# A change to a kernel

A Trainium2 kernel in raw Bass. Each change is traced through the code before it is run; then its result is given, and at the end why.

## The inputs

From the reference program:

~~~python
kernel_name = 'mk_macaron_d1_jaxref_r4_aebc8a'
_drawn_inputs = setup_inputs
def setup_inputs(seed: int=0):
    np.random.seed(seed)
    _w = jnp.asarray
    def _L0_attn_setup():
        import jax, jax.numpy as jnp
        import numpy as np
        NUM_HEADS = 16
        LN_EPS = 1e-05
        FEAT_EPS = 0.0001
        key = jax.random.key(seed)
        ks = jax.random.split(key, 4)
        B, L, D = (2, 512, 256)
        scale = 0.02
        return {'x': jax.random.normal(ks[0], (B, L, D), dtype=jnp.float32), 'Wqkv': jax.random.normal(ks[1], (3 * D, D), dtype=jnp.float32) * scale, 'bqkv': jnp.zeros((3 * D,), dtype=jnp.float32), 'Wout': jax.random.normal(ks[2], (D, D), dtype=jnp.float32) * scale, 'bout': jnp.zeros((D,), dtype=jnp.float32), 'gamma': jnp.ones((D,), dtype=jnp.float32), 'beta': jnp.zeros((D,), dtype=jnp.float32)}
    _L0_attn_in = _L0_attn_setup()
    def _L0_ffn_setup():
        import jax, jax.numpy as jnp
        import numpy as np
        BLOCK = 16
        _GRID = jnp.array([0.0, 0.5, 1.0, 1.5, 2.0, 3.0, 4.0, 6.0], dtype=jnp.float32)
        _MID = jnp.array([0.25, 0.75, 1.25, 1.75, 2.5, 3.5, 5.0], dtype=jnp.float32)
        def fp4_quant_dequant(x):
            shape = x.shape
            xb = x.reshape(shape[:-1] + (shape[-1] // BLOCK, BLOCK))
            scale = jnp.max(jnp.abs(xb), axis=-1, keepdims=True) / 6.0
            scale = jnp.maximum(scale, jnp.float32(1e-12))
            xn = xb / scale
            idx = jnp.searchsorted(_MID, jnp.abs(xn))
            q = _GRID[idx] * jnp.sign(xn) * scale
            return q.reshape(shape)
        def fp4_linear(x, w):
            xq = fp4_quant_dequant(x)
            wq = fp4_quant_dequant(w)
            return jnp.einsum('bsk,nk->bsn', xq, wq)
        key = jax.random.key(seed)
        k1, k2, k3, k4 = jax.random.split(key, 4)
        H, I = (256, 704)
        x = jax.random.normal(k1, (4, 1024, H), dtype=jnp.float32)
        w_gate = jax.random.normal(k2, (I, H), dtype=jnp.float32) * 0.02
        w_up = jax.random.normal(k3, (I, H), dtype=jnp.float32) * 0.02
        w_down = jax.random.normal(k4, (H, I), dtype=jnp.float32) * 0.02
        return {'x': x, 'w_gate': w_gate, 'w_up': w_up, 'w_down': w_down}
    _L0_ffn_in = _L0_ffn_setup()
    _d = {'L0_attn_x': _L0_attn_in['x'], 'L0_attn_Wqkv': _L0_attn_in['Wqkv'], 'L0_attn_bqkv': _L0_attn_in['bqkv'], 'L0_attn_Wout': _L0_attn_in['Wout'], 'L0_attn_bout': _L0_attn_in['bout'], 'L0_attn_gamma': _L0_attn_in['gamma'], 'L0_attn_beta': _L0_attn_in['beta'], 'L0_ffn_w_gate': _L0_ffn_in['w_gate'], 'L0_ffn_w_up': _L0_ffn_in['w_up'], 'L0_ffn_w_down': _L0_ffn_in['w_down']}
    _x0 = _d['L0_attn_x']
    _d['L0_attn_x'] = jax.random.normal(jax.random.fold_in(jax.random.key(seed), 1), (16, 1024, 256), dtype=_x0.dtype)
    del _x0
    return _d
def setup_inputs(seed=0):
    import zlib
    import numpy as np
    out = dict(_drawn_inputs(seed))
    spreads = {'L0_attn_bqkv': (0.0, 0.1),
     'L0_attn_bout': (0.0, 0.1),
     'L0_attn_gamma': (1.0, 0.2),
     'L0_attn_beta': (0.0, 0.1)}
    factors = {'L0_ffn_w_gate': 3.281, 'L0_ffn_w_up': 3.259, 'L0_ffn_w_down': 3.286}
    for name, (base, spread) in spreads.items():
        noise = np.random.default_rng([zlib.crc32(name.encode()), seed]).standard_normal(out[name].shape)
        drawn = base * np.exp(spread * noise) if base else spread * noise
        out[name] = jnp.asarray(drawn.astype(out[name].dtype))
    for name, factor in factors.items():
        out[name] = (out[name] * factor).astype(out[name].dtype)
    return out
~~~

## The kernel

This version passes the check below. Parts that the changes do not touch are left out, as marked.

~~~python
from contextlib import ExitStack
from dataclasses import dataclass
from typing import Callable
import math
import concourse.bass as bass
from concourse import mybir
F32 = mybir.dt.float32
F16 = mybir.dt.float16
BF16 = mybir.dt.bfloat16
I16 = mybir.dt.int16
I32 = mybir.dt.int32
ALU = mybir.AluOpType
ACT = mybir.ActivationFunctionType
AXX = mybir.AxisListType.X
RMAX = bass.bass_isa.ReduceOp.max
P = 128
D = 256
DC = D // P
INNER = 704
WP = 88
WT = INNER // WP
BLK = 16
XB = D // BLK
HB = INNER // BLK
HEADS, E = 16, 16
LN_EPS = 1e-5
FEAT_EPS = 1e-4
# ... lines 28 to 44 left out
def column(ap, t):
    return ap[:, bass.ds(t, 1)]
def valid(t, n):
    return not isinstance(t, int) or 0 <= t < n
# ... lines 49 to 57 left out
def stages(eng, N, ffn_0, attn, ffn_1, ffn_ahead=6, between=None):
    first, ahead = 6, 4
# ... lines 60 to 78 left out
def macaron(nc, x, wqkv, bqkv, wout, bout, gamma, beta, wg, wu, wd, out):
    B, L, _ = x.shape
    N = B * L // P
# ... lines 82 to 84 left out
    with ExitStack() as whole:
        def sem(name):
            return whole.enter_context(nc.semaphore(name))
        def sbuf(name, shape, dt=F32, scope=whole):
            return scope.enter_context(nc.sbuf_tensor(name, shape, dt))
        x_sb = sbuf("x_sb", [P, N, D])
        wgu_hi = sbuf("wgu_hi", [P, DC, 2 * INNER], F16)
        wgu_lo = sbuf("wgu_lo", [P, DC, 2 * INNER], F16)
        wd_hi = sbuf("wd_hi", [P, HLC, D], F16)
        wd_lo = sbuf("wd_lo", [P, HIC, D], F16)
# ... lines 95 to 101 stand in the diff
        A = attention_constants(sbuf, N)
        area = (nc.sbuf_base + 31) // 32 * 32
        sbuf("stage_area", [P, (nc.sbuf_usable_end - nc.sbuf_base) // 4 - 16])
# ... lines 105 to 107 left out
        attn_added = sem("attn_added")
# ... lines 109 to 155 left out
def prepare_ffn(nc, sem, scratch, wg, wu, wd, wgu_hi, wgu_lo, wd_hi, wd_lo, unscale, ident, ident16, minus_half, eps, minus_one, offsets):
    NG = WT * XB
    ND = DC * HB
    with ExitStack() as scope:
        names = ("gate", "up", "down")
        rows = (WP, WP, P)
        nblk = (NG, NG, ND)
        taken = 0
        def sb(shape, dt=F32):
            nonlocal taken
            cols = math.prod(shape[1:]) * (1 if dt == F32 else 0.5)
            first, taken = taken, taken + -(-int(cols) // 8) * 8
            part = scratch[0:shape[0], first:first + int(cols)]
            return part if dt == F32 else part.bitcast(dt)
        raw = [sb([r, b * BLK]) for r, b in zip(rows, nblk)]
        scale = [sb([r, b]) for r, b in zip(rows, nblk)]
# ... lines 172 to 180 left out
        ps = scope.enter_context(nc.psum_tensor("ps_prep", [P, 4, 1024], F16))
        loaded = [sem(f"w_loaded_{n}") for n in names]
# ... lines 183 to 210 left out
        def vector(dve):
            n_step = 0
            def then(ins):
                nonlocal n_step
                n_step += 1
                ins.then_inc(step, 1)
                dve.wait_ge(step, n_step)
# ... lines 218 to 286 left out
X_AHEAD = 4
W = INNER + D
# ... lines 289 to 301 left out
def ffn(nc, S, T, at, N, half, x_sb, x_t, out_t, wgu_hi, wgu_lo, wd_hi, wd_lo, unscale, minus_half, eps, minus_one, offsets,
        x_loaded, attn_added, stored):
    base, round_base = half * N, half * (N + X_AHEAD)
    with ExitStack() as scope:
        place = FFN_PLACES[half]
        def sb(name, shape, dt=F32):
            return at(f"ffn{half}_{name}", place[name], shape, dt)
        def pair(name, shape, dt=F32):
            return [at(f"ffn{half}_{name}{j}", place[name][j], shape, dt) for j in range(2)]
        def psum(name, shape, dt=F32):
            return scope.enter_context(nc.psum_tensor(f"ffn{half}_{name}", shape, dt))
        scaled_x, squares = sb("scaled_x", [P, D], BF16), pair("squares", [P, D], BF16)
        neg_mean, var = pair("neg_mean", [P, 1]), pair("var", [P, 1])
        rstd, shift = pair("rstd", [P, 1]), pair("shift", [P, 1])
        silu = sb("silu", [P, INNER])
        hx = pair("hx", [P, W])
        scale = pair("scale", [P, W // BLK])
        y = sb("y", [P, W])
        quarter = sb("quarter", [P, W], I16)
        odd = sb("odd", [P, W], F16)
# ... lines 322 to 327 left out
        x_hl = pair("x_hl", [P, 2 * D], F16)
# ... lines 329 to 340 left out
        def ready(eng, name, t, k=1, per=1):
            eng.wait_ge(S[name], (t + base) * per + k)
        def freed(eng, name, t, bufs, per=1):
            before = t + base - bufs + 1
            if not (isinstance(before, int) and before <= 0):
                eng.wait_ge(S[name], before * per)
# ... lines 347 to 353 left out
        def round_freed(eng, name, r, bufs):
            before = r + X_AHEAD + round_base - bufs + 1
# ... lines 356 to 366 left out
                sp.sem_inc(S["turn"], 1)
# ... lines 368 to 375 left out
                sp.sem_inc(S["turn"], 1)
                freed(sp, "up_done", tx, 2)
                sp.sem_inc(S["turn"], 1)
# ... lines 379 to 381 left out
                sp.sem_inc(S["turn"], 1)
                freed(sp, "down_done", th, 2)
                sp.sem_inc(S["turn"], 1)
# ... lines 385 to 387 left out
                sp.sem_inc(S["turn"], 1)
                sp.dma_start(out_t[to], x_sb[:, to, :]).then_inc(stored, 16)
        def vector_step(dve, i, par):
            oth = 1 - par
            th, tx, ta = i, i + X_AHEAD, i - 4
# ... lines 393 to 408 left out
                nc.vector.tensor_scalar(scale[par][:, at], amax[:, at], 1.0 / (6.0 * HALF_MIN), MIN_SCALE / HALF_MIN, ALU.mult, ALU.max).then_inc(S["scale"], 1)
# ... lines 410 to 445 left out
        def gpsimd_step(pool, i, par):
            th, tx, ts = i - 2, i + 2, i + 5
            oth = 1 - par
            if valid(ts, N):
                ready(pool, "var", ts)
# ... lines 451 to 457 stand in the diff
                round_ready(pool, "q", i - 2)
                ready(pool, "x_scale_lo", tx)
                turned_before(pool, "xT", tx, par)
                nc.gpsimd.tensor_tensor(blocks(x_hl[par][:, 0:D]), blocks(q[par][:, INNER:]), over_block(x_scale_hi[par][:], XB), ALU.mult)
            if valid(ts, N):
                nc.gpsimd.tensor_scalar(shift[oth][:], neg_mean[oth][:], 16.0, rstd[oth][:], ALU.mult, ALU.mult).then_inc(S["shift"], 1)
# ... lines 464 to 470 left out
                nc.gpsimd.tensor_tensor(blocks(h_hl[par][:, INNER:]), blocks(q[par][:, 0:INNER]), over_block(h_scale_lo[par][:], HB), ALU.mult).then_inc(S["h_split"], 1)
        def scalar_step(act, i, par):
            oth = 1 - par
            tg, ts, tm, tn = i, i - 1, i + 6, i + 5
# ... lines 475 to 509 left out
            if back:
                round_ready(act, "quarter", i - 1)
                round_freed(act, "q", i - 1, 1)
                nc.scalar.activation(odd[:, back], quarter[:, back], ACT.Identity, bias=offsets[:, 1:2], scale=HALF_MIN / 4.0).then_inc(S["odd"], 1)
            if valid(tn, N):
                nc.scalar.activation(hx[oth][:, INNER:], x_sb[:, tn, :], ACT.Identity, bias=shift[oth][:], scale=rstd[oth][:]).then_inc(S["xn"], 1)
# ... lines 516 to 522 stand in the diff
                freed(pe, "silu", tg, 2)
                freed(pe, "h", tg, 2)
                terms = [(c, wgu_hi, c % DC) for c in range(2 * DC)] + [(c, wgu_lo, c) for c in range(DC)]
                for s, (a, b) in enumerate(GU_SLICES):
                    for n, (c, w, k) in enumerate(terms):
                        last = nc.tensor.matmul(ps_gu[par][:, a:b], xT[par][:, c, :], w[:, k, a:b], start=(n == 0), stop=(n == len(terms) - 1))
# ... lines 529 to 531 left out
            if valid(td, N):
# ... lines 533 to 537 left out
                for n, (c, w) in enumerate(terms):
                    last = nc.tensor.matmul(ps_down[:, 0:D], hT[par][:, c, :], w[:, c, :], start=(n == 0), stop=(n == len(terms) - 1))
                last.then_inc(S["down_done"], 1)
        return Programs(sync_step, None, vector_step, gpsimd_step, scalar_step, tensor_step)
# ... lines 542 to 548 stand in the diff
QT = 3 * DC
@dataclass
class Constants:
    w_hi: object
    w_lo: object
    unscale: object
    o_scale: object
    one: object
    rows: object
    causal: object
    diag: object
    even: object
# ... lines 561 to 567 stand in the diff
    keep: object
# ... lines 569 to 586 stand in the diff
        def pair(name, shape, dt=F32):
            return [at(f"attn_{name}{j}", ATTN_PLACES[name][j], shape, dt) for j in range(2)]
# ... lines 589 to 596 stand in the diff
        xT = pair("xT", [P, 2 * DC, P], F16)
        expo = pair("expo", [P, 2 * DC, P])
        q_feat = pair("q_feat", [P, DC, P])
        q_rows = pair("q_rows", [P, DC, 2, P])
        k_eo = pair("k_eo", [P, DC, 2, 2, SUB])
        k_nat = sb("k_nat", [P, D])
# ... lines 603 to 624 stand in the diff
        def freed(eng, name, t, bufs, per=1):
            before = t - bufs + 1
            if not (isinstance(before, int) and before <= 0):
                eng.wait_ge(S[name], before * per)
        def last_turned(eng, name):
            for even_odd in ("_even", "_odd"):
                eng.wait_ge(F[name + even_odd], N * 8)
        def half(s):
# ... lines 633 to 643 stand in the diff
            eng.wait_ge(S[name + ("_even", "_odd")[par]], (t - par) * 8 + 16)
        def turned_before(eng, name, t, par):
            if not (isinstance(t, int) and t < 2):
                turned(eng, name, t - 2, par)
        def sync_step(sp, i, par):
# ... lines 649 to 652 left out
                sp.sem_inc(S["turn"], 1)
                freed(sp, "num_done", tv, 2)
                sp.sem_inc(S["turn"], 1)
# ... lines 656 to 660 left out
                sp.sem_inc(S["turn"], 1)
                freed(sp, "v_done", tx, 2)
                sp.sem_inc(S["turn"], 1)
                sp.dma_start_transpose(xT[oth][:], x_hl[oth][:]).then_inc(S["xT" + even_odd], 16)
            if valid(to, N):
                ready(sp, "o_split", to)
                sp.sem_inc(S["turn"], 1)
                freed(sp, "proj_done", to, 2)
                sp.sem_inc(S["turn"], 1)
                sp.dma_start_transpose(oT[oth][:], o_hl[oth][:]).then_inc(S["oT" + even_odd], 16)
        def vector_step(dve, i, par):
            oth = 1 - par
            ts, tf, tm, tz, ta = i + 4, i + 1, i - 1, i - 3, i - 4
# ... lines 674 to 680 stand in the diff
                    dve.wait_ge(S["consts"], CONSTS)
                dve.wait_ge(F["added"], ts + 1)
                freed(dve, "stats", ts, 1)
                freed(dve, "shift", ts, 2)
                nc.vector.bn_stats(bn6[:], x_sb[:, ts, :]).then_inc(S["sums"], 1)
            if valid(tz, N):
                ready(dve, "z_sums", tz)
            if valid(ts, N):
# ... lines 689 to 721 stand in the diff
                                        causal[:].unsqueeze(1).to_broadcast([P, 4 * PAIRS, SUB]), ALU.mult).then_inc(S["masked"], 1)
            if valid(i, N):
                ready(dve, "kv_done", i)
# ... lines 725 to 734 stand in the diff
            if isinstance(i, int) and i == -2:
                pool.wait_ge(F["q"], N + X_AHEAD)
                for j in range(2):
                    nc.gpsimd.memset(v_nat[j][:], 1.0).then_inc(set_up, 1)
                    nc.gpsimd.memset(v_eo[j][:], 0.0).then_inc(set_up, 1)
            if isinstance(i, int) and i == 1:
                last_turned(pool, "hT")
                nc.gpsimd.memset(before[0][:], 0.0).then_inc(set_up, 1)
                pool.wait_ge(set_up, 5)
# ... lines 744 to 786 stand in the diff
            if valid(to, N):
                ready(pool, "o_hi", to)
                nc.gpsimd.tensor_tensor(o_hl[oth][:, D:], o[:], o_hl[oth][:, 0:D], ALU.subtract).then_inc(S["o_split"], 1)
# ... lines 790 to 801 stand in the diff
                nc.scalar.activation(q_feat[par][:], expo[par][:, 0:DC, :], ACT.Identity, bias=feat_eps[:]).then_inc(S["q_feat"], 1)
                for j in range(2):
                    last = nc.scalar.activation(q_rows[par][:, :, j, :], expo[par][:, 0:DC, :], ACT.Identity, bias=of_pair_eps[:, j:j + 1], scale=of_pair[:, j:j + 1])
                last.then_inc(S["q_rows"], 1)
            if valid(tf, N):
# ... lines 807 to 810 left out
                freed(act, "q_rows", tf, 2)
                freed(act, "k_odd", tf, 2)
                freed(act, "kT_done", tf, 2)
# ... lines 814 to 819 stand in the diff
                freed(act, "kv_done", tf, 2)
                if not (isinstance(tf, int) and tf < 2):
                    placed(act, tf - 2, oth)
                nc.scalar.activation(v_nat[oth][:].rearrange("p a j w -> p (a j) w")[:, :, 0:E], blocks(ps_v), ACT.Copy, scale=unscale[:, 0:1]).then_inc(S["v_nat"], 1)
# ... lines 824 to 830 stand in the diff
            if valid(to, N):
                ready(act, "o_ready", to)
                turned_before(act, "oT", to, oth)
                nc.scalar.activation(o_hl[oth][:, 0:D], o[:], ACT.Copy).then_inc(S["o_hi"], 1)
        def three_terms(aT):
            return [(aT[:, c], w, c % DC) for c, w in [(c, A.w_hi) for c in range(2 * DC)] + [(c, A.w_lo) for c in range(DC)]]
# ... lines 837 to 848 stand in the diff
                    pe.wait_ge(S["w_turned"], 32)
                    pe.wait_ge(F["h"], N)
                turned(pe, "xT", tf, oth)
                freed(pe, "feat", tf, 1)
                terms = three_terms(xT[oth])
                for col in range(2 * DC):
# ... lines 855 to 863 stand in the diff
            if valid(tn, N):
                if isinstance(tn, int) and tn == 0:
                    pe.wait_ge(F["added"], N)
                ready(pe, "mid", tn)
                if not (isinstance(tn, int) and tn == 0):
                    pe.wait_ge(S["before"], tn)
                ready(pe, "q_feat", tn)
# ... lines 871 to 908 stand in the diff
                freed(pe, "z_gamma", to, 1)
                nc.tensor.matmul(ps_z[:, 0:D], ones3[:], bout3[:], start=True, stop=False)
                terms = three_terms(oT[par])
                for n, (aT, w, k) in enumerate(terms):
# ... lines 913 to 921 stand in the diff
        cols = math.prod(shape[1:]) * (1 if dt == F32 else 0.5)
        first, taken = taken, taken + -(-int(cols) // 8) * 8
        part = scratch[0:shape[0], first:first + int(cols)]
        return part if dt == F32 else part.bitcast(dt)
    raw_all, hi, lo = sb([P, (QT + DC) * D]), sb([P, (QT + DC) * D], F16), sb([P, (QT + DC) * D], F16)
    raw = raw_all.rearrange("p (t k) -> p t k", k=D)
    top, gtop, pow2, up2 = [sb([P, 2]) for _ in range(4)]
    o_up, o_down, z_up = [sb([P, 1]) for _ in range(3)]
    bias = sb([P, QT])
# ... lines 931 to 934 left out
    step, top_ready, gtop_ready, scaled, split = sem("qkv_step"), sem("qkv_top"), sem("qkv_gtop"), sem("qkv_scaled"), sem("qkv_split")
    loaded, filled, chosen, done = sem("attn_w_loaded"), sem("attn_filled"), sem("attn_chosen"), S["consts"]
# ... lines 937 to 947 stand in the diff
            sp.dma_start(raw[j * E:(j + 1) * E, 2 * DC:QT, :], wqkv[pair_of].rearrange("(a e) k -> e a k", a=2)).then_inc(loaded, 16)
            sp.dma_start(bias[j * E:(j + 1) * E, 2 * DC:QT], bqkv[pair_of].rearrange("(a e) -> e a", a=2), allow_slow_non_contiguous=True).then_inc(loaded, 16)
        for j, v in enumerate((bout, gamma, beta)):
            sp.dma_start(rows[:, j, :], v.unsqueeze(0).to_broadcast([P, D])).then_inc(loaded, 16)
    def turn(sp):
# ... lines 953 to 956 left out
    def gpsimd(pool):
        nc.gpsimd.memset(causal_all, 1.0).then_inc(filled, 1)
        nc.gpsimd.memset(diag[:], 1.0).then_inc(filled, 1)
        nc.gpsimd.memset(keep[:], 1.0).then_inc(filled, 1)
        nc.gpsimd.memset(A.feat_eps[:], FEAT_EPS).then_inc(done, 1)
# ... lines 962 to 967 stand in the diff
        nc.gpsimd.affine_select(out=diag[:], in_=diag[:], compare_op=ALU.is_ge, fill=0.0, base=0,
                                pattern=[[0, DC], [-E, 2 * PAIRS]], channel_multiplier=1).then_inc(chosen, 1)
# ... lines 970 to 983 left out
    def vector(dve):
        n_step = 0
        def then(ins):
            nonlocal n_step
            n_step += 1
            ins.then_inc(step, 1)
            dve.wait_ge(step, n_step)
        dve.wait_ge(with_bias, 2)
        for w, at in enumerate(parts):
            last = nc.vector.tensor_reduce(top[:, w:w + 1], raw_all[:, at], AXX, ALU.max, apply_absolute_value=True)
        last.then_inc(top_ready, 1)
        dve.wait_ge(causal_ready, 1)
        for a in range(2):
            at = slice(a * SUB, (a + 1) * SUB)
            nc.vector.tensor_copy(A.causal[at], causal_all[at, at]).then_inc(done, 1)
# ... lines 999 to 1004 stand in the diff
        dve.wait_ge(even_ready, 1)
        nc.vector.tensor_scalar(A.odd[:], A.even[:], -1.0, 1.0, ALU.mult, ALU.add).then_inc(done, 1)
# ... lines 1007 to 1016 left out
        then(nc.vector.reciprocal(o_up, o_down))
        then(nc.vector.tensor_scalar(unscale[:, 0:1], pow2[:, 0:1], 1.0 / WS, None, ALU.mult))
# ... lines 1019 to 1027 stand in the diff
            then(nc.vector.tensor_copy(part3[k], spare))
            then(nc.vector.tensor_tensor(spare, spare, part3[k], ALU.subtract))
        then(nc.vector.tensor_scalar(rest, part3[0], ident[0:3, 0:1], None, ALU.mult))
# ... lines 1031 to 1051 left out
~~~

## The check

Each version is built for the chip and then run in the instruction-level simulator with its race detector on. The run must end, and the outputs must be finite and agree with the reference within bounds. A version can fail by a data race, a semaphore race, a deadlock, NaN or inf, wrong values, a read of memory that it has not written, or a refusal by the build. The simulator fills memory that was never written with NaN and refuses most reads of bytes that still belong to an earlier tile.

## Change 1, to the kernel above

~~~diff
--- before.py
+++ after.py
@@ -95,7 +95,7 @@
         unscale = sbuf("unscale", [P, 4])
         ident = sbuf("ident", [P, P])
         ident16 = sbuf("ident16", [P, P], F16)
-        minus_half = sbuf("minus_half", [P, 1])
+        minus_half = sbuf("minus_half", [P, 2])
         eps = sbuf("eps", [P, 1])
         minus_one = sbuf("minus_one", [P, 1])
         offsets = sbuf("offsets", [P, 2])
@@ -451,7 +451,7 @@
                 freed(pool, "xn", ts, 2)
                 nc.gpsimd.tensor_tensor(rstd[oth][:], var[oth][:], eps[:], ALU.add).then_inc(S["var_eps"], 1)
                 ready(pool, "var_eps", ts)
-                nc.gpsimd.tensor_tensor(rstd[oth][:], rstd[oth][:], minus_half[:], ALU.pow).then_inc(S["rstd"], 1)
+                nc.gpsimd.tensor_tensor(rstd[oth][:], rstd[oth][:], minus_half[:, 0:1], ALU.pow).then_inc(S["rstd"], 1)
             if valid(ts, N):
                 ready(pool, "rstd", ts)
             if valid(tx, N):
@@ -516,7 +516,7 @@
         def tensor_step(pe, i, par):
             tg, td = i, i - 4
             if valid(tg, N):
-                if half == 1 and isinstance(tg, int) and tg == 1:
+                if half == 1 and isinstance(tg, int) and tg == 0:
                     pe.wait_ge(T["kv_first"], N)
                     pe.wait_ge(T["o_ready"], N)
                 turned(pe, "xT", tg, par)
@@ -542,7 +542,7 @@
 ATTN_SEMS = ("sums", "stats", "var", "rstd", "shift", "xn", "x_hi", "x_split", "turn", "xT_even", "xT_odd", "qk_done", "relu", "exp", "feat", "k_even", "k_odd",
              "q_feat", "q_rows", "v_done", "v_nat", "v_eo_even", "v_eo_odd", "kT_done", "k_nat", "scores_done", "masked", "kv_done", "kv_first", "kv_second",
              "mid", "before", "num_done", "den", "rden", "o_ready", "o_hi", "o_split", "oT_even", "oT_odd", "proj_done",
-             "z_sums", "z_stats", "z_var", "z_rstd", "z_gamma", "x_beta", "consts", "w_turned")
+             "z_sums", "z_stats", "z_gamma", "x_beta", "consts", "w_turned")
 SUB = P // 2
 PAIRS = P // (2 * E)
 VW = E + 1
@@ -561,7 +561,8 @@
     odd: object
     of_pair: object
     of_pair_eps: object
-    z_eps: object
+    eps2: object
+    own: object
     ones3: object
     bout3: object
     feat_eps: object
@@ -569,18 +570,18 @@
 def attention_constants(sbuf, N):
     def sb(name, shape, dt=F32):
         return sbuf("attn_" + name, shape, dt)
-    return Constants(sb("w_hi", [P, QT + DC, DC, P], F16), sb("w_lo", [P, QT + DC, DC, P], F16), sb("unscale", [P, 2]), sb("o_scale", [P, 2]), sb("one", [P, 1]),
+    return Constants(sb("w_hi", [P, QT + DC, DC, P], F16), sb("w_lo", [P, QT + DC, DC, P], F16), sb("unscale", [P, 2]), sb("o_scale", [P, 3]), sb("one", [P, 1]),
                      sb("rows", [P, 3, D]), sb("causal", [P, SUB]), sb("diag", [P, DC, 2 * PAIRS]), sb("even", [P, 1]), sb("odd", [P, 1]),
-                     sb("of_pair", [P, 2]), sb("of_pair_eps", [P, 2]), sb("z_eps", [P, 1]), sb("ones3", [P, P], BF16), sb("bout3", [P, D], BF16),
+                     sb("of_pair", [P, 2]), sb("of_pair_eps", [P, 2]), sb("eps2", [P, 2]), sb("own", [P, DC, PAIRS]), sb("ones3", [P, P], BF16), sb("bout3", [P, D], BF16),
                      sb("feat_eps", [P, 1]), sb("keep", [P, N]))
-ATTN_PLACES = {"o": 0, "oT": (1024, 2048), "o_hl": (3072, 4096), "mid": (5632, 6720), "before": (7808, 8896), "first": 9984, "second": 11264, "k_nat": 12352, "zg": 13376,
+ATTN_PLACES = {"o": 0, "oT": (1024, 2048), "o_hl": (3072, 4096), "mid": (5632, 6176), "before": (6720, 7264), "first": 7808, "second": 11264, "k_nat": 12352, "zg": 13376,
                "k_eo": (15104, 17152), "scores": 19200, "v_nat": (23296, 24384), "v_eo": (25472, 27648), "q_feat": (29824, 30848), "q_rows": (31872, 33920),
                "expo": (35968, 38016), "xT": (40064, 41088), "x_hl": (42112, 43136), "xn": 44160,
-               "bn6": 45184, "z_bn6": 45216, "mv": (45248, 45280), "z_mv": (45312, 45344), "rstd": (45376, 45408), "shift": (45440, 45472), "z_rstd": (45504, 45536),
+               "bn6": 45184, "z_bn6": 45216, "mv": (45248, 45280), "rstd": (45376, 45408), "shift": (45440, 45472),
                "den": 45568, "rden": 45632}
 def attention(nc, S, at, N, x_sb, A, ident, minus_half, eps, F, attn_added, set_up):
-    unscale, o_scale, one, rows, causal, diag, even, odd, of_pair, of_pair_eps, z_eps, ones3, bout3, feat_eps, keep = (
-        A.unscale, A.o_scale, A.one, A.rows, A.causal, A.diag, A.even, A.odd, A.of_pair, A.of_pair_eps, A.z_eps, A.ones3, A.bout3, A.feat_eps, A.keep)
+    unscale, o_scale, one, rows, causal, diag, even, odd, of_pair, of_pair_eps, eps2, own, ones3, bout3, feat_eps, keep = (
+        A.unscale, A.o_scale, A.one, A.rows, A.causal, A.diag, A.even, A.odd, A.of_pair, A.of_pair_eps, A.eps2, A.own, A.ones3, A.bout3, A.feat_eps, A.keep)
     with ExitStack() as scope:
         def sb(name, shape, dt=F32):
             return at("attn_" + name, ATTN_PLACES[name], shape, dt)
@@ -589,8 +590,8 @@
         def psum(name, shape, dt=F32):
             return scope.enter_context(nc.psum_tensor("attn_" + name, shape, dt))
         bn6 = sb("bn6", [P, 6])
-        mv = pair("mv", [P, 2])
-        rstd = pair("rstd", [P, 1])
+        mv = pair("mv", [P, 4])
+        rstd = pair("rstd", [P, 2])
         shift = pair("shift", [P, 1])
         xn = sb("xn", [P, D])
         x_hl = pair("x_hl", [P, 2 * D], F16)
@@ -603,22 +604,20 @@
         v_nat = pair("v_nat", [P, 2, HEADS // 2, VW])
         v_eo = pair("v_eo", [P, 2, 2, HEADS // 2, VW])
         scores = sb("scores", [P, 2, DC, 2, 2, SUB])
-        first, second = sb("first", [P, HEADS, VW]), sb("second", [P, HEADS, VW])
-        mid = pair("mid", [P, HEADS, VW])
-        before = pair("before", [P, HEADS, VW])
+        first, second = sb("first", [P, DC, PAIRS, VW]), sb("second", [P, DC, PAIRS, VW])
+        mid = pair("mid", [P, DC, PAIRS, VW])
+        before = pair("before", [P, DC, PAIRS, VW])
         den, rden = sb("den", [P, HEADS]), sb("rden", [P, HEADS])
         o = sb("o", [P, D])
         o_hl = pair("o_hl", [P, 2 * D], F16)
         oT = pair("oT", [P, 2 * DC, P], F16)
         z_bn6 = sb("z_bn6", [P, 6])
-        z_mv = pair("z_mv", [P, 2])
-        z_rstd = pair("z_rstd", [P, 1])
         zg = sb("zg", [P, D])
         ps_qk = psum("ps_qk", [P, 2 * DC, P])
-        ps_kT_v = psum("ps_kT_v", [P, 512])
+        ps_kT_first = psum("ps_kT_first", [P, 512])
         ps_sc = psum("ps_sc", [P, 2, DC, 2, 2, SUB])
-        ps_kv = psum("ps_kv", [P, 2, 512])
-        ps_num = psum("ps_num", [P, HEADS, VW])
+        ps_v_second = psum("ps_v_second", [P, 512])
+        ps_num = psum("ps_num", [P, 2, 512])
         ps_z = psum("ps_z", [P, 512])
         def ready(eng, name, t, k=1, per=1):
             eng.wait_ge(S[name], t * per + k)
@@ -633,11 +632,15 @@
             return slice(s * SUB, (s + 1) * SUB)
         def quarter(u):
             return slice(u * SUB // 2, (u + 1) * SUB // 2)
-        ps_kT, ps_v = ps_kT_v[:, 0:D], ps_kT_v[:, D:2 * D]
+        ps_kT, ps_v = ps_kT_first[:, 0:D], ps_v_second[:, 0:D]
+        WIDE = DC * PAIRS * VW
+        num = ps_num[:, :, 0:WIDE].rearrange("p g (h w) -> p g h w", w=VW)
         def half_state(s):
-            return ps_kv[:, s, 0:HEADS * VW].rearrange("p (h w) -> p h w", w=VW)
+            return (ps_kT_first, ps_v_second)[s][:, D:D + WIDE]
+        def by_head(ap):
+            return ap.rearrange("p c k w -> p (c k) w")
         def own_head():
-            return diag[:].rearrange("p c h -> p (c h)").unsqueeze(2).to_broadcast([P, HEADS, VW])
+            return own[:].rearrange("p c k -> p (c k)").unsqueeze(2).to_broadcast([P, DC * PAIRS, VW])
         def placed(eng, t, par):
             eng.wait_ge(S[("v_eo_even", "v_eo_odd")[par]], (t - par) * 32 + 64)
         def turned(eng, name, t, par):
@@ -674,7 +677,8 @@
             if valid(tz, N):
                 ready(dve, "proj_done", tz)
                 freed(dve, "z_stats", tz, 1)
-                freed(dve, "z_rstd", tz, 2)
+                if not (isinstance(tz, int) and tz < 2):
+                    dve.wait_ge(S["rstd"], tz + 5)
                 nc.vector.bn_stats(z_bn6[:], ps_z[:, 0:D]).then_inc(S["z_sums"], 1)
             if valid(ts, N):
                 if isinstance(ts, int) and ts == 0:
@@ -689,33 +693,33 @@
                 ready(dve, "sums", ts)
             if valid(ta, N):
                 ready(dve, "x_beta", ta)
-                ready(dve, "z_rstd", ta)
+                dve.wait_ge(S["rstd"], ta + 7)
                 ready(dve, "z_gamma", ta)
-                nc.vector.scalar_tensor_tensor(x_sb[:, ta, :], zg[:], z_rstd[par][:], x_sb[:, ta, :], ALU.mult, ALU.add).then_inc(attn_added, 1)
+                nc.vector.scalar_tensor_tensor(x_sb[:, ta, :], zg[:], rstd[par][:, 1:2], x_sb[:, ta, :], ALU.mult, ALU.add).then_inc(attn_added, 1)
             if valid(tz, N):
-                nc.vector.bn_aggr(z_mv[oth][:], z_bn6[:]).then_inc(S["z_stats"], 1)
+                nc.vector.bn_aggr(mv[oth][:, 2:4], z_bn6[:]).then_inc(S["z_stats"], 1)
             if valid(ts, N):
-                nc.vector.bn_aggr(mv[par][:], bn6[:]).then_inc(S["stats"], 1)
+                nc.vector.bn_aggr(mv[par][:, 0:2], bn6[:]).then_inc(S["stats"], 1)
             if valid(tz, N):
                 ready(dve, "z_stats", tz)
-                nc.vector.scalar_tensor_tensor(zg[:], ps_z[:, 0:D], z_mv[oth][:, 0:1], rows[:, 1, :], ALU.subtract, ALU.mult).then_inc(S["z_gamma"], 1)
+                nc.vector.scalar_tensor_tensor(zg[:], ps_z[:, 0:D], mv[oth][:, 2:3], rows[:, 1, :], ALU.subtract, ALU.mult).then_inc(S["z_gamma"], 1)
             if valid(i, N) and not (isinstance(i, int) and i == 0):
                 ready(dve, "mid", tm)
                 ready(dve, "kv_second", tm)
                 freed(dve, "num_done", i, 2)
-                nc.vector.scalar_tensor_tensor(before[par][:], mid[oth][:], column(keep, i), second[:], ALU.mult, ALU.add).then_inc(S["before"], 1)
+                nc.vector.scalar_tensor_tensor(by_head(before[par][:]), by_head(mid[oth][:]), column(keep, i), by_head(second[:]), ALU.mult, ALU.add).then_inc(S["before"], 1)
             if valid(tf, N):
                 ready(dve, "exp", tf)
                 nc.vector.scalar_tensor_tensor(expo[oth][:], ps_qk[:], unscale[:, 0:1], expo[oth][:], ALU.mult, ALU.max).then_inc(S["feat"], 1)
             if valid(tm, N):
                 ready(dve, "num_done", tm)
-                nc.vector.tensor_scalar(den[:], ps_num[:, :, E], 4.0 * FEAT_EPS, None, ALU.add).then_inc(S["den"], 1)
+                nc.vector.tensor_scalar(den[:].rearrange("p (g h) -> p g h", g=2), num[:, :, :, E], 4.0 * FEAT_EPS, o_scale[:, 2:3], ALU.add, ALU.mult).then_inc(S["den"], 1)
                 ready(dve, "den", tm)
                 nc.vector.reciprocal(rden[:], den[:]).then_inc(S["rden"], 1)
                 ready(dve, "rden", tm)
                 freed(dve, "o_split", tm, 1)
-                nc.vector.scalar_tensor_tensor(o[:].rearrange("p (h e) -> p h e", e=E), ps_num[:, :, 0:E], o_scale[:, 0:1],
-                                               rden[:].unsqueeze(2).to_broadcast([P, HEADS, E]), ALU.mult, ALU.mult).then_inc(S["o_ready"], 1)
+                nc.vector.tensor_tensor(o[:].rearrange("p (g h e) -> p g h e", g=2, e=E), num[:, :, :, 0:E],
+                                        rden[:].rearrange("p (g h) -> p g h", g=2).unsqueeze(3).to_broadcast([P, 2, HEADS // 2, E]), ALU.mult).then_inc(S["o_ready"], 1)
             if valid(i, N):
                 ready(dve, "scores_done", i)
                 nc.vector.tensor_tensor(scores[:].rearrange("p g c s j q -> p (g c s j) q"), ps_sc[:].rearrange("p g c s j q -> p (g c s j) q"),
@@ -725,10 +729,10 @@
                 freed(dve, "mid", i, 1)
                 if isinstance(i, int) and i == 0:
                     last_turned(dve, "hT")
-                nc.vector.tensor_tensor(first[:], half_state(0), own_head(), ALU.mult).then_inc(S["kv_first"], 1)
+                nc.vector.tensor_tensor(by_head(first[:]), half_state(0).rearrange("p (h w) -> p h w", w=VW), own_head(), ALU.mult).then_inc(S["kv_first"], 1)
             if valid(i, N) and not (isinstance(i, int) and i == N - 1):
                 freed(dve, "before", i, 1)
-                nc.vector.scalar_tensor_tensor(second[:], half_state(1), column(keep, i + 1), own_head(), ALU.mult, ALU.mult).then_inc(S["kv_second"], 1)
+                nc.vector.scalar_tensor_tensor(by_head(second[:]), half_state(1).rearrange("p (h w) -> p h w", w=VW), column(keep, i + 1), own_head(), ALU.mult, ALU.mult).then_inc(S["kv_second"], 1)
         def gpsimd_step(pool, i, par):
             oth = 1 - par
             tn, tb, to, tz = i + 3, i - 2, i - 1, i - 3
@@ -744,43 +748,39 @@
             if valid(i, N):
                 ready(pool, "feat", i)
                 freed(pool, "scores_done", i, 2)
-            if valid(tn, N):
-                if isinstance(tn, int) and tn == 0:
-                    pool.wait_ge(S["consts"], CONSTS)
-                    for j in range(2):
-                        nc.gpsimd.memset(x_hl[j][:, D - 1:D], 1.0)
-                        nc.gpsimd.memset(x_hl[j][:, 2 * D - 1:], 0.0)
-                ready(pool, "stats", tn)
-                freed(pool, "xn", tn, 2)
-                nc.gpsimd.tensor_tensor(rstd[oth][:], mv[oth][:, 1:2], eps[:], ALU.add).then_inc(S["var"], 1)
+            if isinstance(tn, int) and tn == 0:
+                pool.wait_ge(S["consts"], CONSTS)
+                for j in range(2):
+                    nc.gpsimd.memset(x_hl[j][:, D - 1:D], 1.0)
+                    nc.gpsimd.memset(x_hl[j][:, 2 * D - 1:], 0.0)
             if valid(to, N):
                 ready(pool, "kv_first", to)
                 if not (isinstance(to, int) and to == 0):
                     pool.wait_ge(S["before"], to)
                 freed(pool, "num_done", to, 2)
-                nc.gpsimd.tensor_tensor(mid[oth][:], before[oth][:], first[:], ALU.add).then_inc(S["mid"], 1)
+                nc.gpsimd.tensor_tensor(by_head(mid[oth][:]), by_head(before[oth][:]), by_head(first[:]), ALU.add).then_inc(S["mid"], 1)
             if valid(i, N):
                 k = expo[par][:, DC:2 * DC, :].rearrange("p c (s t) -> p c s t", s=2)
                 nc.gpsimd.tensor_scalar(k_eo[par][:, :, :, 0, :], k, FEAT_EPS, even[:], ALU.add, ALU.mult).then_inc(S["k_even"], 1)
                 nc.gpsimd.tensor_scalar(k_eo[par][:, :, :, 1, :], k, FEAT_EPS, odd[:], ALU.add, ALU.mult).then_inc(S["k_odd"], 1)
+            both = slice(0 if valid(tn, N) else 1, 2 if valid(tz, N) else 1)
             if valid(tn, N):
-                ready(pool, "var", tn)
-                nc.gpsimd.tensor_tensor(rstd[oth][:], rstd[oth][:], minus_half[:], ALU.pow).then_inc(S["rstd"], 1)
+                ready(pool, "stats", tn)
+                freed(pool, "xn", tn, 2)
             if valid(tz, N):
                 ready(pool, "z_stats", tz)
                 if not (isinstance(tz, int) and tz < 2):
                     pool.wait_ge(attn_added, tz - 1)
+            if valid(tn, N) or valid(tz, N):
+                nc.gpsimd.tensor_tensor(rstd[oth][:, both], mv[oth][:].rearrange("p (s two) -> p s two", two=2)[:, both, 1], eps2[:, both], ALU.add).then_inc(S["var"], 1)
+                pool.wait_ge(S["var"], i + 4)
+                nc.gpsimd.tensor_tensor(rstd[oth][:, both], rstd[oth][:, both], minus_half[:, both], ALU.pow).then_inc(S["rstd"], 1)
             if valid(tn, N):
-                ready(pool, "rstd", tn)
-            if valid(tz, N):
-                nc.gpsimd.tensor_tensor(z_rstd[oth][:], z_mv[oth][:, 1:2], z_eps[:], ALU.add).then_inc(S["z_var"], 1)
-            if valid(tn, N):
-                nc.gpsimd.tensor_scalar(shift[oth][:], mv[oth][:, 0:1], -1.0, rstd[oth][:], ALU.mult, ALU.mult).then_inc(S["shift"], 1)
+                pool.wait_ge(S["rstd"], i + 4)
             if valid(tb, N):
                 nc.gpsimd.tensor_tensor(x_sb[:, tb, :], x_sb[:, tb, :], rows[:, 2, :], ALU.add).then_inc(S["x_beta"], 1)
-            if valid(tz, N):
-                ready(pool, "z_var", tz)
-                nc.gpsimd.tensor_tensor(z_rstd[oth][:], z_rstd[oth][:], minus_half[:], ALU.pow).then_inc(S["z_rstd"], 1)
+            if valid(tn, N):
+                nc.gpsimd.tensor_scalar(shift[oth][:], mv[oth][:, 0:1], -1.0, rstd[oth][:, 0:1], ALU.mult, ALU.mult).then_inc(S["shift"], 1)
             if valid(tn, N):
                 ready(pool, "x_hi", tn)
                 nc.gpsimd.tensor_tensor(x_hl[oth][:, D:2 * D - 1], xn[:, 0:D - 1], x_hl[oth][:, 0:D - 1], ALU.subtract).then_inc(S["x_split"], 1)
@@ -790,12 +790,6 @@
         def scalar_step(act, i, par):
             oth = 1 - par
             tn, tf, to = i + 3, i + 1, i - 1
-            if valid(i, N):
-                ready(act, "kT_done", i)
-                freed(act, "kv_done", i, 1)
-                if isinstance(i, int) and i == 0:
-                    act.wait_ge(F["h_split"], N)
-                nc.scalar.activation(k_nat[:], ps_kT, ACT.Identity, bias=feat_eps[:]).then_inc(S["k_nat"], 1)
             if valid(i, N):
                 ready(act, "feat", i)
                 freed(act, "num_done", i, 2)
@@ -814,6 +808,13 @@
                 nc.scalar.activation(expo[oth][:], ps_qk[:], ACT.Relu, bias=one[:], scale=unscale[:, 1:2]).then_inc(S["relu"], 1)
                 ready(act, "relu", tf)
                 nc.scalar.activation(expo[oth][:], expo[oth][:], ACT.Exp, scale=-1.0).then_inc(S["exp"], 1)
+            if valid(i, N):
+                ready(act, "kT_done", i)
+                freed(act, "kv_done", i, 1)
+                if isinstance(i, int) and i == 0:
+                    act.wait_ge(F["h_split"], N)
+                nc.scalar.activation(k_nat[:], ps_kT, ACT.Identity, bias=feat_eps[:]).then_inc(S["k_nat"], 1)
+            if valid(tf, N):
                 if isinstance(tf, int) and tf == 0:
                     act.wait_ge(set_up, 4)
                 ready(act, "v_done", tf)
@@ -824,7 +825,7 @@
             if valid(tn, N):
                 ready(act, "shift", tn)
                 freed(act, "x_split", tn, 1)
-                nc.scalar.activation(xn[:], x_sb[:, tn, :], ACT.Identity, bias=shift[oth][:], scale=rstd[oth][:]).then_inc(S["xn"], 1)
+                nc.scalar.activation(xn[:], x_sb[:, tn, :], ACT.Identity, bias=shift[oth][:], scale=rstd[oth][:, 0:1]).then_inc(S["xn"], 1)
                 ready(act, "xn", tn)
                 turned_before(act, "xT", tn, oth)
                 nc.scalar.activation(x_hl[oth][:, 0:D - 1], xn[:, 0:D - 1], ACT.Copy).then_inc(S["x_hi"], 1)
@@ -837,12 +838,6 @@
         def tensor_step(pe, i, par):
             oth = 1 - par
             tf, tn, to = i + 1, i - 1, i - 2
-            if valid(i, N):
-                ready(pe, "feat", i)
-                ready(pe, "v_nat", i)
-                for c in range(DC):
-                    last = nc.tensor.transpose(ps_kT[:, c * P:(c + 1) * P], expo[par][:, DC + c, :], ident[:])
-                last.then_inc(S["kT_done"], 1)
             if valid(tf, N):
                 if isinstance(tf, int) and tf == 0:
                     pe.wait_ge(S["consts"], CONSTS)
@@ -855,9 +850,17 @@
                     for n, (aT, w, k) in enumerate(terms):
                         last = nc.tensor.matmul(ps_qk[:, col, :], w[:, col, k], aT, start=(n == 0), stop=(n == len(terms) - 1))
                 last.then_inc(S["qk_done"], 1)
+            if valid(i, N):
+                ready(pe, "feat", i)
+                freed(pe, "kv_first", i, 1)
+                for c in range(DC):
+                    last = nc.tensor.transpose(ps_kT[:, c * P:(c + 1) * P], expo[par][:, DC + c, :], ident[:])
+                last.then_inc(S["kT_done"], 1)
             if valid(tf, N):
                 if valid(i, N):
-                    ready(pe, "k_nat", i)
+                    ready(pe, "v_nat", i)
+                    if not (isinstance(i, int) and i == 0):
+                        pe.wait_ge(S["kv_second"], i)
                 for n, (aT, w, k) in enumerate(terms):
                     last = nc.tensor.matmul(ps_v.rearrange("p (t m) -> p t m", t=DC), aT, w[:, 2 * DC:QT, k], start=(n == 0), stop=(n == len(terms) - 1))
                 last.then_inc(S["v_done"], 1)
@@ -871,38 +874,45 @@
                 placed(pe, tn, oth)
                 ready(pe, "masked", tn)
                 freed(pe, "o_ready", tn, 1)
-                for c in range(DC):
-                    for u in range(4):
-                        st = (before, mid)[u // 2]
-                        nc.tensor.matmul(ps_num[quarter(u), c * 2 * PAIRS:(c + 1) * 2 * PAIRS, :], q_feat[oth][:, c, quarter(u)], st[oth][:, c * 2 * PAIRS:(c + 1) * 2 * PAIRS, :],
-                                         start=True, stop=False, skip_group_check=True)
-                    for j in range(PAIRS):
-                        h = 2 * (c * PAIRS + j)
-                        for u in range(4):
-                            s, r = u // 2, u % 2
-                            last = nc.tensor.matmul(ps_num[quarter(u), h:h + 2, :], scores[:, j // 2, c, s, j % 2, quarter(r)], v_eo[oth][:, s, :, c * PAIRS + j, :],
-                                                    start=False, stop=(j == PAIRS - 1), skip_group_check=True)
-                last.then_inc(S["num_done"], 1)
             if valid(i, N):
                 ready(pe, "k_odd", i)
                 ready(pe, "q_rows", i)
                 freed(pe, "masked", i, 1)
+            if valid(tn, N):
+                for c in range(DC):
+                    for r in range(PAIRS):
+                        for u in range(4):
+                            s, m = u // 2, u % 2
+                            h = c * PAIRS + r % 2 * 2
+                            nc.tensor.matmul(num[quarter(u), r // 2, h:h + 2, :], scores[:, r // 2, c, s, r % 2, quarter(m)], v_eo[oth][:, s, :, c * PAIRS + r, :],
+                                             start=(c == 0 and r % 2 == 0), stop=False, skip_group_check=True)
+                for c in range(DC):
+                    for s, st in enumerate((before, mid)):
+                        for g in range(2):
+                            last = nc.tensor.matmul(num[half(s), g, c * PAIRS:(c + 1) * PAIRS, :], q_feat[oth][half(g), c, half(s)], st[oth][half(g), c],
+                                                    start=False, stop=True, skip_group_check=True)
+                last.then_inc(S["num_done"], 1)
+            if valid(i, N):
                 for c in range(DC):
                     for s in range(2):
-                        for g in range(2):
-                            last = nc.tensor.matmul(ps_sc[:, g, c, s], k_eo[par][half(g), c, s], q_rows[par][half(g), c, :, half(s)], start=True, stop=True)
+                        for a in range(2):
+                            for g in range(2):
+                                last = nc.tensor.matmul(ps_sc[half(a), g, c, s], k_eo[par][half(g), c, s, a], q_rows[par][half(g), c, :, half(s)], start=True, stop=True)
                 last.then_inc(S["scores_done"], 1)
             if valid(i, N):
                 ready(pe, "k_nat", i)
-                ready(pe, "v_nat", i)
-                freed(pe, "kv_first", i, 1)
-                if not (isinstance(i, int) and i == 0):
-                    pe.wait_ge(S["kv_second"], i)
+                pe.sem_inc(S["turn"], 1)
+                ready(pe, "v_nat", i + 1 if valid(tf, N) else i)
+                if not valid(tf, N):
+                    pe.wait_ge(S["kv_second"], N - 1)
+                pe.sem_inc(S["turn"], 1)
                 for c in range(DC):
-                    for s in range(2):
-                        own = v_nat[par][half(s), :, c * PAIRS:(c + 1) * PAIRS, :].rearrange("p a j w -> p j a w")
-                        last = nc.tensor.matmul(half_state(s)[:, c * 2 * PAIRS:(c + 1) * 2 * PAIRS, :].rearrange("p (j a) w -> p j a w", a=2),
-                                                k_nat[half(s), c * P:(c + 1) * P], own, start=True, stop=True)
+                    for g in range(2):
+                        for s in range(2):
+                            j = c * PAIRS + g * 2
+                            own_v = v_nat[par][half(s), :, j:j + 2, :].rearrange("p a j w -> p j a w")
+                            last = nc.tensor.matmul(half_state(s)[half(g), c * PAIRS * VW:(c + 1) * PAIRS * VW].rearrange("p (j a w) -> p j a w", a=2, w=VW),
+                                                    k_nat[half(s), c * P + g * SUB:c * P + (g + 1) * SUB], own_v, start=True, stop=True)
                 last.then_inc(S["kv_done"], 1)
             if valid(to, N):
                 turned(pe, "oT", to, par)
@@ -913,9 +923,9 @@
                     last = nc.tensor.matmul(ps_z[:, 0:D].rearrange("p (t m) -> p t m", t=DC), aT, w[:, QT:, k], start=False, stop=(n == len(terms) - 1))
                 last.then_inc(S["proj_done"], 1)
         return Programs(sync_step, None, vector_step, gpsimd_step, scalar_step, tensor_step)
-CONSTS = 11
+CONSTS = 14
 def prepare_attention(nc, sem, S, scratch, CH, wqkv, bqkv, wout, bout, gamma, beta, ident, A):
-    unscale, o_scale, rows, diag, of_pair, z_eps, bout3, keep = A.unscale, A.o_scale, A.rows, A.diag, A.of_pair, A.z_eps, A.bout3, A.keep
+    unscale, o_scale, rows, diag, of_pair, eps2, bout3, keep = A.unscale, A.o_scale, A.rows, A.diag, A.of_pair, A.eps2, A.bout3, A.keep
     taken = 0
     def sb(shape, dt=F32):
         nonlocal taken
@@ -937,11 +947,14 @@
     diag_ready, even_ready = sem("attn_diag"), sem("attn_even")
     zero_rows, centred, with_bias = sem("attn_zero_rows"), sem("attn_w_centred"), sem("attn_w_with_bias")
     causal_ready, pair_ready = sem("attn_causal"), sem("attn_pairs")
-    LOADS = 6 + 2 * (HEADS // 2)
+    LOADS = 5 + 2 * DC + 2 * (HEADS // 2)
     parts = (slice(0, QT * D), slice(QT * D, (QT + DC) * D))
     def sync(sp):
         sp.dma_start(raw[:, 0:2 * DC, :], wqkv[0:2 * D].rearrange("(t p) k -> p t k", p=P)).then_inc(loaded, 16)
-        sp.dma_start(raw[:, QT:, :], wout.rearrange("(t p) k -> p t k", p=P)).then_inc(loaded, 16)
+        for n in range(DC):
+            for g in range(2):
+                sp.dma_start(raw[:, QT + n, g * P:(g + 1) * P].rearrange("p (c m) -> p c m", c=DC),
+                             wout[n * P:(n + 1) * P].rearrange("p (c g m) -> p g c m", c=DC, g=2)[:, g]).then_inc(loaded, 16)
         sp.dma_start(bias[:, 0:2 * DC], bqkv[0:2 * D].rearrange("(t p) -> p t", p=P), allow_slow_non_contiguous=True).then_inc(loaded, 16)
         for j in range(HEADS // 2):
             pair_of = slice(2 * D + j * 2 * E, 2 * D + (j + 1) * 2 * E)
@@ -962,6 +975,7 @@
         nc.gpsimd.memset(A.ones3[:], 1.0).then_inc(done, 1)
         nc.gpsimd.memset(bout3[:], 0.0).then_inc(zero_rows, 1)
         nc.gpsimd.memset(A.one[:], 1.0).then_inc(done, 1)
+        nc.gpsimd.memset(eps2[:, 0:1], LN_EPS).then_inc(done, 1)
         pool.wait_ge(filled, 3)
         nc.gpsimd.affine_select(out=causal_all, in_=causal_all, compare_op=ALU.is_ge, fill=0.0, base=0,
                                 pattern=[[1, P]], channel_multiplier=-1).then_inc(causal_ready, 1)
@@ -999,6 +1013,7 @@
         dve.wait_ge(diag_ready, 1)
         nc.vector.tensor_reduce(A.even[:], diag[:].rearrange("p c (j a) -> p c a j", a=2)[:, 0, 0, :], AXX, ALU.max).then_inc(even_ready, 1)
         nc.vector.tensor_reduce(in_pair, diag[:, 0, :].rearrange("p (j a) -> p j a", a=2), AXX, ALU.max).then_inc(pair_ready, 1)
+        nc.vector.tensor_tensor(A.own[:], diag[:, :, 0:PAIRS], diag[:, :, PAIRS:], ALU.add).then_inc(done, 1)
         dve.wait_ge(pair_ready, 1)
         then(nc.vector.tensor_tensor(of_pair[:], in_pair[:, 0:2], in_pair[:, 2:4], ALU.add))
         nc.vector.tensor_scalar(A.of_pair_eps[:], of_pair[:], FEAT_EPS, None, ALU.mult).then_inc(done, 1)
@@ -1019,9 +1034,10 @@
         nc.vector.tensor_scalar(unscale[:, 1:2], pow2[:, 0:1], -1.0 / WS, None, ALU.mult).then_inc(done, 1)
         nc.vector.tensor_scalar(o_scale[:, 0:1], o_up, WS, None, ALU.mult).then_inc(done, 1)
         then(nc.vector.tensor_scalar(o_down, o_down, 1.0 / WS, None, ALU.mult))
+        nc.vector.tensor_copy(o_scale[:, 2:3], o_down).then_inc(done, 1)
         then(nc.vector.tensor_scalar(o_scale[:, 1:2], pow2[:, 1:2], 1.0 / WS, o_down, ALU.mult, ALU.mult))
         then(nc.vector.reciprocal(z_up, o_scale[:, 1:2]))
-        then(nc.vector.tensor_scalar(z_eps[:], z_up, LN_EPS, z_up, ALU.mult, ALU.mult))
+        then(nc.vector.tensor_scalar(eps2[:, 1:2], z_up, LN_EPS, z_up, ALU.mult, ALU.mult))
         dve.wait_ge(zero_rows, 1)
         then(nc.vector.tensor_scalar(spare, rows[0:3, 0, :], z_up[0:3], None, ALU.mult))
         for k in range(2):
~~~

### Trace

1. Hunks in order.
   - `minus_half` becomes `[P, 2]`; the FFN reads `[:, 0:1]`.
   - FFN half 1 moves the PE waits on `T["kv_first"]` and `T["o_ready"]` from `tg == 1` to `tg == 0`.
   - `z_var` and `z_rstd` go; `z_eps` becomes `eps2` `[P, 2]`; `own` `[P, 2, 4]` is new; `o_scale` gets a third column.
   - `ATTN_PLACES`: `mid`, `before`, `first` shrink and move; `mv` is `[P, 4]`, `rstd` `[P, 2]`.
   - PSUM: `ps_kT_first`, `ps_v_second`, and `ps_num` in two banks.
   - DVE: packed state, `den` scaled, `o` from `tensor_tensor`.
   - Pool: one add and one pow serve both norms.
   - ACT: `k_nat` moves after `exp`.
   - PE: QK first, then kT, V, num, scores, kv.
   - Preparation: `CONSTS` 14, wout in four permuted loads, `LOADS` changed, writers of `eps2`, `own` and `o_scale[:, 2:3]`.

2. Constants. The new `done` increments are the `eps2[:, 0:1]` memset, `A.own` and the `o_scale[:, 2:3]` copy, so 11 + 3 = 14. `LOADS`: one QK load, 2*DC = 4 wout loads, one bias, three rows = 9 = 5 + 4, plus 16. `eps2[:, 1:2]` is written through `then`, in the place of `z_eps`. `A.own` reads `diag` after `dve.wait_ge(diag_ready, 1)`. Who writes `minus_half` column 1? That fill is left out; no printed line shows a one-column fill.

3. Norm counters. N = 16*1024/128 = 128. Pool increments `rstd` once per step from i = -3 (tn = 0) to i = 130 (tz = 127). The ranges -3..124 and 3..130 overlap, so the count after step i is i+4, which agrees with both pool waits.
   - DVE reads tile ta, made at pool step ta+3, and waits for ta+7. Correct.
   - DVE overwrites `mv[oth][:, 2:4]` for tz after the pool read of tz-2, made at step tz+1, count tz+5. Correct.
   - Parities: tn = i+3 and tz = i-3 both have parity `oth`; ta = i-4 has parity `par`, matching `rstd[par][:, 1:2]`.

4. Can the joined operation overwrite a live column? Column 0 has `freed(pool, "xn", tn, 2)`, column 1 has `attn_added >= tz-1`. `mv[par][:, 0:2]` has `freed(dve, "shift", ts, 2)`. At i < 3 `both` is `slice(0, 1)`, at i > 124 `slice(1, 2)`, so unwritten columns are not read. Closed by those waits.

5. Does the join deadlock? Pool step i waits for `z_stats(i-3)` from DVE step i, which first needs `proj_done(i-3)` from PE step i-1. That PE step needs `mid(i-2)` and `k_odd(i-1)`, which pool issues before its join in step i-1. It also needs `v_nat(i)`, which ACT step i-1 issues before waiting for `shift`. DVE's own `shift` wait in step i needs pool step i-1. Every edge goes back; no cycle.

6. PSUM sizes: `ps_qk` 1 bank, `ps_kT_first` 1, `ps_sc` 2, `ps_v_second` 1, `ps_num` 2, `ps_z` 1, eight in all. The state ends at column 256 + 136 = 392 of 512.

7. Bank sharing in a middle step i = 10.
   - kT(10) waits `kv_first >= 10`, so DVE has read state 9. ACT reads kT(10), and kv(10) waits for `k_nat(10)` before writing that bank.
   - V(11) waits `v_nat(10)` and `kv_second >= 10`; kv(10) waits `ready(pe, "v_nat", 11)`.
   - At i = 127 no V follows; PE waits `v_nat >= 128` and `kv_second >= 127`, and 127 increments exist.
   
   The Trainium skill's PSUM page forbids two engines in one bank and quadrant; these waits separate them.

8. PE order for i = 10: QK(11) needs `feat(10)` from DVE step 9; kT(10) likewise. ACT does `exp(11)`, then `k_nat(10)`, then `v_nat(11)`, the order in which PE produces the inputs. num(9) needs `before(9)` from DVE step 9 and `mid(9)` from pool step 10, ahead of its join. No cycle. The two `pe.sem_inc(S["turn"], 1)` raise a counter on which no printed line waits.

9. Accumulation in `num`. For each bank g = r // 2 and each quarter u, the first matmul is c = 0, r = 2g, with `start=True`. The rest use `start=False`; their columns have clear bits, so they overwrite. The state matmuls then cover four heads per c and add. Only one start per bank and quadrant, as the skill's PSUM page requires. Row tiles: `half(g)` goes to bank g in num and scores, and `half(s)` to its own bank in kv, so different half-row tiles do not meet in one bank.

10. Head indices. In bank g, local head c*4 + 2(r%2) + a is global 8c + 4g + 2(r%2) + a. The state rows `half(g)` of chunk c are heads 8c+4g..8c+4g+3, and `own` selects p//16 mod 4. In kv, `j = c * PAIRS + g * 2` takes the same heads. Scores split the former 128 output rows into `half(a)`, unchanged in content.

11. Is `o` now permuted against wout? `o` index is g*128 + c*64 + m; the loads place wout column c*128 + g*64 + m at g*128 + c*64 + m. They match. `o_down` was divided by WS, hence 1/(o_up*WS); scaling `den` by it replaces multiplication by `o_scale[:, 0:1]`. The epsilon is added first, so values agree. Each new DVE operation takes one PSUM tensor input, which is legal; `o` uses three free dims.

12. SBUF places. A packed state takes 8*17*4 = 544 bytes: mid 5632/6176, before 6720/7264, first 7808..8352, no overlap. DVE waits `last_turned(dve, "hT")` before its first `first`, and pool before its first `mid` and `before`. The FFN places themselves are left out; before the change the region 5632..11072 held `mid`, `before` and `first` under the same waits.

13. Hand-over to FFN 1. Bank 1 of attention is now last read by `kv_first`, so waiting at `tg == 0` covers the first gate/up write; `o_ready >= N` covers `ps_num`. Could it hang? `o_ready(127)` needs PE attention step 128. The order of that step against FFN step 0 is in `stages`, left out; the move demands it one FFN step earlier than before. No printed line places it after.

14. Forecast. Counts, banks, head order and lifetimes all agree. The riskiest access is kv writing beside V and kT in shared banks, closed by the `k_nat`, `v_nat(i+1)` and `kv_second` waits. Residual doubt lies in unseen `stages`, FFN places and the `minus_half` fill. A pass is expected.

Verdict before the run: it passes the check (chance of passing: 82 in 100).

### Result

The version passed the check. It also gave the right result on a Trainium2 chip.

## Why change 1 passed

A near version failed with a data race:

~~~text
PsumBankConflict: PSUM bank conflict (core 0): PE WRITE(attn_ps_v_second) and the earlier DVE READ(attn_ps_v_second) both use PSUM bank 4, partitions 0-31, and nothing orders them: the earlier instruction is DVE instruction #3529 and engine PE is only synchronized with DVE instructions through #3528.
[cut]
~~~

From that version to this one:

~~~diff
--- before.py
+++ after.py
@@ -868,7 +868,16 @@
                 if isinstance(tn, int) and tn == 0:
                     pe.wait_ge(F["added"], N)
+                ready(pe, "mid", tn)
+                if not (isinstance(tn, int) and tn == 0):
+                    pe.wait_ge(S["before"], tn)
+                ready(pe, "q_feat", tn)
                 placed(pe, tn, oth)
                 ready(pe, "masked", tn)
                 freed(pe, "o_ready", tn, 1)
+            if valid(i, N):
+                ready(pe, "k_odd", i)
+                ready(pe, "q_rows", i)
+                freed(pe, "masked", i, 1)
+            if valid(tn, N):
                 for c in range(DC):
                     for r in range(PAIRS):
@@ -878,8 +887,4 @@
                             nc.tensor.matmul(num[quarter(u), r // 2, h:h + 2, :], scores[:, r // 2, c, s, r % 2, quarter(m)], v_eo[oth][:, s, :, c * PAIRS + r, :],
                                              start=(c == 0 and r % 2 == 0), stop=False, skip_group_check=True)
-                ready(pe, "mid", tn)
-                if not (isinstance(tn, int) and tn == 0):
-                    pe.wait_ge(S["before"], tn)
-                ready(pe, "q_feat", tn)
                 for c in range(DC):
                     for s, st in enumerate((before, mid)):
@@ -889,7 +894,4 @@
                 last.then_inc(S["num_done"], 1)
             if valid(i, N):
-                ready(pe, "k_odd", i)
-                ready(pe, "q_rows", i)
-                freed(pe, "masked", i, 1)
                 for c in range(DC):
                     for s in range(2):
@@ -900,5 +902,9 @@
             if valid(i, N):
                 ready(pe, "k_nat", i)
+                pe.sem_inc(S["turn"], 1)
                 ready(pe, "v_nat", i + 1 if valid(tf, N) else i)
+                if not valid(tf, N):
+                    pe.wait_ge(S["kv_second"], N - 1)
+                pe.sem_inc(S["turn"], 1)
                 for c in range(DC):
                     for g in range(2):
~~~

The kv block was the easiest place to break. `half_state(1)` now lies in `ps_v_second`, and the old direct wait before kv, `pe.wait_ge(S["kv_second"], i)`, moved to the V matmuls under `valid(tf, N)`. In middle steps kv inherits it: V(i+1) waits for it first on PE. At i = 127 no V(128) is issued, so only this line keeps kv(127) behind the DVE read of state 126:

`if not valid(tf, N): pe.wait_ge(S["kv_second"], N - 1)`

The near version lacks that line. Its message sets a PE write of `attn_ps_v_second` in bank 4 against DVE instruction #3529, with PE synchronized only through #3528. The message names no semaphore; likely #3528 is `kv_first(126)`, which kT(127) awaits, and #3529 is `kv_second(126)`, the next DVE instruction and the last of DVE step 126. The threshold is reachable: DVE skips `kv_second` at i = N - 1, which leaves 127 increments.

The deciding rule is in both the message and the Trainium skill's PSUM page: two engines must not use one bank and quadrant unordered. The unchanged kernel was protected by the direct wait before every kv but the first, which has no earlier state to protect. The other moved waits concern `mid`, `before`, `q_feat`, `k_odd`, `q_rows` and `masked`, and give no order against `kv_second(126)`.

The trace in hindsight. Step 7 decided it: it took the last trip separately and recounted 127 against `kv_second`.

Step 11 has one false phrase: "Each new DVE operation takes one PSUM tensor input". The new `A.own` addition and the `o_scale[:, 2:3]` copy take none; the legality it argues for stands, since none takes two.

The counts in steps 2, 3, 6, 8, 9, 10 and 12 hold on recounting: 14 constants, 9 + 16 loads, `rstd` at i + 4, eight banks.

Steps 2, 12 and 13 rested partly on left-out lines: the `minus_half` fill, the FFN places and `stages`. The pass, in the simulator and on the chip, leaves no failure from them in these runs.

To carry over. When a direct wait is moved onto a neighbouring instruction that runs only under a validity guard, check the first and last trips where that neighbour is absent, and that each PSUM bank writer still waits for the other engine's last read there.
